# A change to a kernel

A Trainium2 kernel in raw Bass. Each change is traced through the code before it is run; then its result is given, and at the end why.

## The inputs

From the reference program:

~~~python
kernel_name = 'mk_gnn_preln_d2_gnn_r8_8da96c'
~~~

The reference program's inputs, by name, type and shape:

~~~text
x: float32 [1250, 512]
src: int32 [21250]
dst: int32 [21250]
edge_attr_20: float32 [21250, 20]
edge_attr_3: float32 [21250, 3]
edge_weight: float32 [21250]
L0_gnn_W_in2f_s: float32 [128, 128]
L0_gnn_W_in2f_v: float32 [128, 128]
L0_gnn_Wf1: float32 [20, 128]
L0_gnn_bf1: float32 [128]
L0_gnn_Wf2: float32 [128, 768]
L0_gnn_bf2: float32 [768]
L0_gnn_W1_s: float32 [256, 128]
L0_gnn_W1_v: float32 [256, 128]
L0_gnn_W2_s: float32 [128, 128]
L0_gnn_W2_v: float32 [128, 128]
L1_gnn_W1: float32 [128, 512]
L1_gnn_b1: float32 [128]
L1_gnn_W2: float32 [64, 128]
L1_gnn_b2: float32 [64]
L1_gnn_Wd1: float32 [128, 64]
L1_gnn_bd1: float32 [128]
L1_gnn_Wd2: float32 [256, 128]
L1_gnn_bd2: float32 [256]
L1_gnn_Wd3: float32 [512, 256]
L1_gnn_bd3: float32 [512]
~~~

## The kernel

This version passes the check below. Parts that the changes do not touch are left out, as marked.

~~~python
from contextlib import ExitStack
import numpy as np
import concourse.bass as bass
import concourse.mybir as mybir
F32 = mybir.dt.float32
BF16 = mybir.dt.bfloat16
F16 = mybir.dt.float16
I32 = mybir.dt.int32
U32 = mybir.dt.uint32
F32R = mybir.dt.float32r
ALU = mybir.AluOpType
ACT = mybir.ActivationFunctionType
AX_X = mybir.AxisListType.X
P = 128
N = 1250
NB = (N + P - 1) // P
NPAD = NB * P
LAST = N - (NB - 1) * P
E = 21250
EP, EC = 125, 170
SW = 64
SB = NPAD // SW
HALF = NPAD // 2
GT = 3
GROUPS = 62
NT = GROUPS * GT
assert NT >= (E + SB * (P - 1)) // P and GROUPS % 2 == 0
NTX = NT + 3 * GT
D = 512
C = 128
RBF = 20
RW = 32
CO, SRCL, KEYS, KEYD, DST = 20, 24, 25, 26, 27
NOBODY = 2000.0
Y0 = float(1.0 / np.sqrt(4.0 * np.pi))
Y1 = float(np.sqrt(3.0 / (4.0 * np.pi)))
EPS = 1e-5
UPPER = -(1 << 12)
UN = 2 * GT
TW = NTX + NTX % 2
BC = 10
BATCHES = EC // BC
assert BATCHES % 2 == 1 and EC % BC == 0
def gnn_kernel(nc, a, out):
    ctx = ExitStack()
    with ctx:
        def sem(name):
            return ctx.enter_context(nc.semaphore(name))
        def keep(name, shape, dt):
            return ctx.enter_context(nc.sbuf_tensor(name, shape, dt))
        rec_dram = nc.dram_tensor("rec_dram", [E + 1, RW], F32).ap()
        node_dram = nc.dram_tensor("node_dram", [NPAD, D], F32).ap()
        AGG = keep("AGG", [P, SB, D], F32)
        AT = keep("AT", [P, SB, HALF], F32)
        X = keep("X", [P, NB, D], F32)
        EIDX = keep("EIDX", [P, NTX], U32)
        FLUSH = keep("FLUSH", [1, NT // UN], I32)
        BLOCK = keep("BLOCK", [1, NT + 1], I32)
# ... lines 59 to 87 left out
def spread(ap, axis, n):
    shape = list(ap.shape)
    shape[axis] = n
    return ap.broadcast_to(shape)
class Chain:
    def __init__(self, engine, semaphore):
        self.engine, self.semaphore, self.count = engine, semaphore, 0
    def link(self, instruction):
        self.count += 1
        instruction.then_inc(self.semaphore, 1)
        self.engine.wait_ge(self.semaphore, self.count)
def prologue(nc, a, k):
    AGG, AT, X, EIDX, FLUSH = k["AGG"], k["AT"], k["X"], k["EIDX"], k["FLUSH"]
# ... lines 101 to 103 left out
    with ExitStack() as ctx:
        def sb(name, shape, dt):
            return ctx.enter_context(nc.sbuf_tensor("sort_" + name, shape, dt))
        def ps(name, shape, dt=F32):
            return ctx.enter_context(nc.psum_tensor("sort_" + name, shape, dt))
        def sem(name):
            return ctx.enter_context(nc.semaphore("sort_" + name))
        REC = sb("REC", [EP, EC, RW], F32)
# ... lines 112 to 124 left out
        MASK = maskflat.rearrange("p (b c) -> p b c", b=SB)
        scanflat = AGG[:, :, :].rearrange("p b d -> p (b d)")[0:EP, 0:SB * EC]
        SCAN = scanflat.rearrange("p (b c) -> p b c", b=SB)
# ... lines 128 to 164 left out
        H = spare[:, 0:2 * D].rearrange("p (i d) -> p i d", i=2)
        HT = spare[:, 2 * D:4 * D].rearrange("p (i c n) -> p i c n", i=2, c=4)
        GS = spare[:, 4 * D:6 * D].rearrange("p (i d) -> p i d", i=2)
# ... lines 168 to 219 left out
        def _(sp):
            sp.dma_start(srci[:, :], a["src"].rearrange("(p c) -> p c", p=EP)).then_inc(s_edges, 16)
            sp.dma_start(dsti[:, :], a["dst"].rearrange("(p c) -> p c", p=EP)).then_inc(s_edges, 16)
            sp.dma_start(dirs[:, :, :], a["edge_attr_3"].rearrange("(p c) i -> p c i", p=EP)).then_inc(s_dirs, 16)
            sp.dma_start(rcut[:, :], a["edge_weight"].rearrange("(p c) -> p c", p=EP)).then_inc(s_dirs, 16)
            sp.wait_ge(s_xzero, 1)
            sp.dma_start(X[:, 0:NB - 1, :],
                         a["x"][0:(NB - 1) * P, :].rearrange("(b p) d -> p b d", p=P)).then_inc(s_x, 16)
            sp.dma_start(X[0:LAST, NB - 1, :], a["x"][(NB - 1) * P:N, :]).then_inc(s_x, 16)
            for i, name in enumerate(("W_in2f_s", "W_in2f_v")):
                sp.dma_start(win[:, i, :], a["L0_gnn_" + name]).then_inc(s_raw, 16)
            sp.dma_start(w1raw[:, :], a["L1_gnn_W1"]).then_inc(s_raw, 16)
            sp.dma_start(w2raw[:, :], a["L1_gnn_W2"]).then_inc(s_raw, 16)
            for i in range(2):
                sp.dma_start(wd1raw[:, i, :], a["L1_gnn_Wd1"]).then_inc(s_raw, 16)
            sp.dma_start(wd2raw[:, :, :], a["L1_gnn_Wd2"].rearrange("(j p) n -> p j n", p=P)).then_inc(s_raw, 16)
            sp.dma_start(wd3raw[:, :, :], a["L1_gnn_Wd3"].rearrange("(j p) n -> p j n", p=P)).then_inc(s_raw, 16)
            sp.dma_start(wf2raw, a["L0_gnn_Wf2"][:, 0:D]).then_inc(s_raw, 16)
            for i in range(3):
                sp.dma_start(bf2r[i:i + 1, :], a["L0_gnn_bf2"][0:D].rearrange("(o n) -> o n", o=1)).then_inc(s_raw, 16)
            for b in range(NB):
                sp.wait_ge(s_gc, b + 1)
                sp.dma_start(node_dram[b * P:(b + 1) * P, :], GS[:, b % 2, :]).then_inc(s_gout[b % 2], 16)
            sp.wait_ge(s_rec, 1)
            sp.dma_start(rec_dram[1:E + 1, :].rearrange("(p c) w -> p c w", p=EP), REC[:, :, :]).then_inc(s_recs, 16)
            sp.dma_start(rec_dram[0:1, :], rec0[:, :]).then_inc(s_recs, 16)
            for i in range(2):
                sp.wait_ge(s_gout[i], 16 * (NB // 2))
            sp.wait_ge(s_recs, 32)
        @block.scalar
        def _(act):
# ... lines 251 to 275 left out
            def normalise(b):
                if b >= 2:
                    act.wait_ge(s_ht, b - 1)
                act.activation(H[:, b % 2, :], X[:, b, :], ACT.Relu, bias=shift[:, b:b + 1],
                               scale=rstd[:, b:b + 1]).then_inc(s_h, 1)
            def turned(b):
                act.wait_ge(s_ht, b + 1)
                if b >= 2:
                    act.wait_ge(s_g, b - 1)
                act.copy(HT[:, b % 2, :, :].rearrange("p c n -> p (c n)"), psT[:, b % 2, :]).then_inc(s_htc, 1)
            normalise(0)
            normalise(1)
# ... lines 288 to 297 left out
            for n, dst in enumerate((k["w1T"][:, :, :].rearrange("p c n -> p (c n)"), None,
                                     k["wd3T"][:, 0, :], k["wd3T"][:, 1, :])):
                act.wait_ge(s_wt, n + 1)
                if dst is not None:
                    act.copy(dst, psW[:, :]).then_inc(s_wtc, 1)
                else:
                    act.copy(k["w2T"][:, :], psW[:, 0:SW])
                    act.copy(k["wd1T"][:, :], psW[:, P:2 * P])
                    act.copy(k["wd2T"][:, :], psW[:, 2 * P:4 * P]).then_inc(s_wtc, 1)
            def scale_lanes(n, r):
                act.wait_ge(s_lane, n + 1)
                act.activation(lpart[:, r, :, :], lhot[:, r, :, :], ACT.Copy, scale=partno[0:EP, :]).then_inc(s_part, 1)
# ... lines 310 to 315 left out
        def _(pool):
            chain = Chain(pool, p_chain)
            pool.memset(X[:, NB - 1, :], 0.0).then_inc(s_xzero, 1)
            pool.memset(wf1[:, :, :], 0.0).then_inc(s_xzero, 1)
            pool.memset(k["epsc"][:, :], EPS)
            pool.memset(k["halfc"][:, :], 0.5)
            pool.memset(zeros[:, :], 0.0)
            pool.memset(ones3[:, :], 1.0)
            pool.memset(REC[:, :, DST + 1:RW], 0.0)
            chain.link(pool.memset(rec0[:, :], 0.0))
            chain.link(pool.memset(rec0[:, SRCL:KEYD + 1], NOBODY))
            pool.iota(iotab[:, :], [[1, SB]], base=0, channel_multiplier=0, allow_small_or_imprecise_dtypes=True)
            pool.iota(colno[:, :], [[1, EC]], base=1, channel_multiplier=0, allow_small_or_imprecise_dtypes=True)
            pool.iota(partno[:, :], [[0, 1]], base=0, channel_multiplier=1, allow_small_or_imprecise_dtypes=True)
            pool.iota(tcol[:, :], [[1, NT + 1]], base=0, channel_multiplier=0, allow_small_or_imprecise_dtypes=True)
            pool.iota(k["iota64"][:, :], [[1, SW]], base=0, channel_multiplier=0, allow_small_or_imprecise_dtypes=True)
            pool.iota(k["iotah"][:, :], [[1, HALF]], base=0, channel_multiplier=0, allow_small_or_imprecise_dtypes=True)
            chain.link(pool.memset(onesf[:, :], 1.0))
            chain.link(pool.affine_select(out=ident[:, :], in_=onesf[:, :], compare_op=ALU.is_equal, fill=0.0, base=0,
                                          pattern=[[-1, P]], channel_multiplier=1))
            pool.affine_select(out=upper[:, :], in_=onesf[:, :], compare_op=ALU.is_ge, fill=0.0, base=-1,
                               pattern=[[1, P]], channel_multiplier=-1).then_inc(s_const, 1)
            pool.wait_ge(s_const, 1)
            pool.sem_inc(s_iden, 1)
            pool.iota(steps[:, :, :], [[1, TW], [0, BC]], base=0, channel_multiplier=0,
                      allow_small_or_imprecise_dtypes=True).then_inc(s_steps, 1)
            pool.wait_ge(s_pos, 1)
            pool.memset(AT[:, :, :], 0.0).then_inc(p_zero, 1)
            pool.wait_ge(s_le, 1)
            for i in range(2):
                pool.wait_ge(s_gout[i], 16 * (NB // 2))
            pool.wait_ge(s_bias, 1)
            pool.memset(AGG[:, :, :], 0.0).then_inc(p_zero, 1)
            pool.wait_ge(p_zero, 2)
        @block.vector
        def _(dve):
# ... lines 352 to 356 left out
            link(dve.tensor_scalar(tmpi[:, :], srci[:, :], SW - 1, None, ALU.bitwise_and))
            dve.tensor_scalar(hi[:, :], dsti[:, :], float(HALF), None, ALU.is_ge).then_inc(v_chain, 1)
            chain.count += 1
            dve.tensor_copy(REC[:, :, SRCL], tmpi[:, :]).then_inc(v_chain, 1)
            chain.count += 1
            link(dve.tensor_copy(REC[:, :, DST].bitcast(U32), dsti[:, :]))
            dve.scalar_tensor_tensor(out=REC[:, :, KEYS], in0=hi[:, :], scalar=float(SW), in1=REC[:, :, SRCL],
                                     op0=ALU.mult, op1=ALU.add)
            dve.scalar_tensor_tensor(out=REC[:, :, KEYD], in0=hi[:, :], scalar=-float(HALF), in1=dsti[:, :],
                                     op0=ALU.mult, op1=ALU.add)
            dve.wait_ge(s_iden, 1)
# ... lines 368 to 415 left out
            link(dve.tensor_tensor(le, spread(tcol[:, :].rearrange("p (t o) -> p t o", o=1), 2, SB - 1),
                                   spread(incl[0:1, 0:SB - 1].rearrange("p (o b) -> p o b", o=1), 1, NT + 1), ALU.is_ge))
            link(dve.tensor_reduce(blkt[:, 1:NT + 2], le, AX_X, ALU.add))
            dve.sem_inc(s_le, 1)
            link(dve.tensor_scalar(blkt[:, 0:1], blkt[:, 1:2], 0.0, None, ALU.add))
            link(dve.memset(blkt[:, NT + 1:NT + 2], float(SB)))
            link(dve.tensor_tensor(neq[:, :], blkt[:, 0:NT + 1], blkt[:, 1:NT + 2], ALU.not_equal))
            for u in range(UN):
                last = dve.tensor_scalar(bits[:, :, u], neq[:, 0:NT].rearrange("p (i u) -> p i u", u=UN)[:, :, u],
                                         float(1 << u), None, ALU.mult)
            link(last)
            link(dve.tensor_reduce(mask[:, :], bits[:, :, :], AX_X, ALU.add))
            dve.tensor_copy(FLUSH[:, :], mask[:, :])
            dve.tensor_copy(k["BLOCK"][:, :], blkt[:, 0:NT + 1])
            dve.wait_ge(s_raw, 16 * 12)
            link(dve.tensor_copy(w2p.rearrange("p (k h f) -> p h f k", k=2, h=2),
# ... lines 432 to 453 left out
            def one_hots(n, r):
                dve.wait_ge(s_hotfree, n + 1)
                cols = bass.ds(BC * n, BC)
                dve.tensor_tensor(lhot[:, r, :, :], steps[0:EP, 0:P, :],
                                  spread(lane[:, cols].rearrange("p (o c) -> p o c", o=1), 1, P),
                                  ALU.is_equal).then_inc(s_lane, 1)
                dve.tensor_tensor(thot[:, r, :, :], steps[0:EP, :, :],
                                  spread(tile[:, cols].rearrange("p (o c) -> p o c", o=1), 1, TW), ALU.is_equal)
                dve.wait_ge(s_lane, n + 1)
                dve.tensor_tensor(lcol[:, r, :, :], lhot[:, r, :, :],
                                  spread(colno[0:EP, cols].rearrange("p (o c) -> p o c", o=1), 1, P),
                                  ALU.mult).then_inc(s_hot, 1)
# ... lines 466 to 473 left out
        def _(pe):
            pe.wait_ge(s_cnt, 1)
            pe.wait_ge(s_iden, 1)
            pe.matmul(psC[0:EP, 0:SB], upper[0:EP, 0:EP], cnt[:, :], start=True, stop=True)
            pe.matmul(psC[:, SB:2 * SB], onesf[0:EP, :], cnt[:, :], start=True, stop=True).then_inc(s_tot, 1)
            def transposes(b):
                pe.wait_ge(s_h, b + 1)
                if b >= 2:
                    pe.wait_ge(s_htc, b - 1)
                h = H[:, b % 2, :]
                hv = h[:, C:D].rearrange("p (c i) -> p i c", i=3)
                pe.transpose(psT[:, b % 2, 0:P], h[:, 0:C], ident[:, :])
                for i in range(3):
                    last = pe.transpose(psT[:, b % 2, P * (i + 1):P * (i + 2)], hv[:, i, :], ident[:, :])
                last.then_inc(s_ht, 1)
            pe.wait_ge(s_raw, 16 * 12)
            transposes(0)
            for b in range(NB):
                if b + 1 < NB:
                    transposes(b + 1)
                pe.wait_ge(s_htc, b + 1)
                if b >= 2:
                    pe.wait_ge(s_gc, b - 1)
                for c in range(4):
                    last = pe.matmul(psG[:, b % 2, P * c:P * (c + 1)], HT[:, b % 2, c, :], win[:, min(c, 1), :],
                                     start=True, stop=True)
                last.then_inc(s_g, 1)
            wd1v = wd1raw[:, :, :].rearrange("p i n -> p (i n)")
            jobs = [
                [(w1raw[:, P * j:P * j + P], P * j, P) for j in range(4)],
                [(w2raw[:, :], 0, SW), (wd1v, P, P), (wd2raw[:, 0, :], 2 * P, P), (wd2raw[:, 1, :], 3 * P, P)],
                [(wd3raw[:, j, 0:P], P * j, P) for j in range(4)],
                [(wd3raw[:, j, P:2 * P], P * j, P) for j in range(4)],
            ]
            for n, job in enumerate(jobs):
                if n:
                    pe.wait_ge(s_wtc, n)
                for src, at, rows in job:
                    last = pe.transpose(psW[:, at:at + rows], src, ident[0:rows, 0:rows])
                last.then_inc(s_wt, 1)
            pe.matmul(psE[:, 0:2 * TW], zeros[0:1, 0:P], zeros[0:1, 0:2 * TW], start=True, stop=False,
                      skip_group_check=True).then_inc(s_hotfree, 2)
            def place(n, r):
                pe.wait_ge(s_hot, n + 1)
                pe.wait_ge(s_part, n + 1)
                for c in range(BC):
                    pe.matmul(psE[:, 0:TW], lpart[:, r, :, c], thot[:, r, :, c], start=False, stop=False,
                              skip_group_check=True)
                    last = pe.matmul(psE[:, TW:2 * TW], lcol[:, r, :, c], thot[:, r, :, c], start=False, stop=False,
                                     skip_group_check=True)
                last.then_inc(s_hotfree, 1)
            with pe.Fori(0, BATCHES // 2) as i:
                for r in range(2):
                    place(2 * i + r, r)
            place(BATCHES - 1, 0)
            pe.matmul(psE[:, 0:2 * TW], zeros[0:1, 0:P], zeros[0:1, 0:2 * TW], start=False, stop=True,
                      skip_group_check=True).then_inc(s_perm, 1)
def edge_loop(nc, k):
    AGG, AT, EIDX, FLUSH, BLOCK = k["AGG"], k["AT"], k["EIDX"], k["FLUSH"], k["BLOCK"]
# ... lines 533 to 535 left out
    with ExitStack() as ctx:
        def sb(name, shape, dt):
            return ctx.enter_context(nc.sbuf_tensor("loop_" + name, shape, dt))
        def ps(name, shape, dt=F32):
            return ctx.enter_context(nc.psum_tensor("loop_" + name, shape, dt))
        def sem(name):
            return ctx.enter_context(nc.semaphore("loop_" + name))
# ... lines 543 to 556 left out
        khot = sb("khot", [P, 2, GT, P], BF16)
        dhot = sb("dhot", [P, 2, GT, HALF], BF16)
        along = sb("along", [P, 2, GT, C], F32)
        prod = sb("prod", [P, 2, 6, C], F32)
        zrow = sb("zrow", [1, D], BF16)
        zerof = sb("zerof", [P, D], F32)
        psW = ps("psW", [P, 2, D])
        psZ = ps("psZ", [P, D])
        psF = ps("psF", [P, D])
        psA = ps("psA", [P, D])
        psN = ps("psN", [P, 2, D])
        staged = sem("staged")
        rec_in = [sem(f"rec_in{q}") for q in range(2)]
# ... lines 570 to 582 left out
        keys_ready = sem("keys_ready")
        shot_ready = sem("shot_ready")
        along_begun = sem("along_begun")
        along_x = sem("along_x")
        along_ready = sem("along_ready")
        w_ready = sem("w_ready")
        prod_done = sem("prod_done")
        summed = sem("summed")
        copied = sem("copied")
        flushed = sem("flushed")
        counts_copied = sem("counts_copied")
        counts_flushed = sem("counts_flushed")
        zeroed = sem("zeroed")
        pool_turn = sem("pool_turn")
        block = ctx.enter_context(nc.Block())
        @block.gpsimd
        def _(pool):
            def gather_rec(q):
                for j in range(GT):
                    pool.indirect_dma_start(out=rec[:, q, j, :], out_offset=None, in_=rec_dram,
                                            in_offset=bass.IndirectOffsetOnAxis(ap=stage[:, q, j:j + 1], axis=0)
                                            ).then_inc(rec_in[q], 16)
            def gather_node(q):
                for j in range(GT):
                    pool.indirect_dma_start(out=node[:, q, j, :], out_offset=None, in_=node_dram,
                                            in_offset=bass.IndirectOffsetOnAxis(
                                                ap=rec[:, q, j, DST:DST + 1].bitcast(U32), axis=0)
                                            ).then_inc(node_in[q], 16)
            pool.wait_ge(staged, 1)
            gather_rec(0)
            pool.wait_ge(staged, 2)
            gather_rec(1)
            pool.wait_ge(rec_in[0], 16 * GT)
            gather_node(0)
            with pool.Fori(0, GROUPS // 2) as i:
                for q in range(2):
                    s = 2 * i + q
                    pool.wait_ge(rec_in[1 - q], 16 * GT * (i + 1 + q))
                    pool.wait_ge(prod_done, GT * s + 1)
                    pool.sem_inc(pool_turn, 1)
                    gather_node(1 - q)
                    pool.wait_ge(staged, s + 3)
                    pool.wait_ge(keys_ready, s + 1)
                    pool.wait_ge(shot_ready, s + 1)
                    pool.wait_ge(along_ready, s + 1)
                    pool.wait_ge(rec_turned, s + 1)
                    pool.wait_ge(node_in[q], 16 * GT * (i + 1))
                    pool.sem_inc(pool_turn, 1)
                    gather_rec(q)
            for q in range(2):
                pool.wait_ge(rec_in[q], 16 * GT * (GROUPS // 2 + 1))
            pool.wait_ge(node_in[0], 16 * GT * (GROUPS // 2 + 1))
        @block.scalar
        def _(act):
            def attributes():
                for j in range(GT):
                    rows = slice(RW * j, RW * j + RBF)
                    last = act.copy(fT[rows, :], psF[rows, 0:P])
                last.then_inc(fT_ready, 1)
            def soften(n):
                act.wait_ge(z_ready, n + 1)
                act.wait_ge(h_added, n + 1)
                act.activation(absz[:, :], psZ[:, 0:GT * P], ACT.Abs, bias=bf1c[:, 0:1]).then_inc(abs_done, 1)
                act.activation(relz[:, :], psZ[:, 0:GT * P], ACT.Relu, bias=bf1c[:, 0:1]).then_inc(z_used, 1)
                act.wait_ge(abs_done, n + 1)
                act.activation(expz[:, :], absz[:, :], ACT.Exp, scale=-1.0).then_inc(exp_done, 1)
                act.wait_ge(exp_done, n + 1)
                act.activation(logz[:, :], expz[:, :], ACT.Ln, bias=halfc[:, 0:1], scale=0.5).then_inc(soft_done, 1)
            def upper(q, n):
                act.wait_ge(h_cut, n + 1)
                act.copy(hu[:, q, :], hcut[:, :]).then_inc(hu_ready, 1)
            def factors(q, n, tiles):
                act.wait_ge(hot_ready, n + 1)
                for j in tiles:
                    for c in range(4):
                        last = act.activation(shot[:, q, j, c, :], hot[:, q, j, :], ACT.Copy,
                                              scale=rec[:, q, j, CO + c:CO + c + 1])
                if tiles[-1] == GT - 1:
                    last.then_inc(shot_ready, 1)
            def begin_along(q):
                for j in range(GT):
                    last = act.activation(along[:, q, j, :], node[:, q, j, C:2 * C], ACT.Copy,
                                          scale=rec[:, q, j, CO + 1:CO + 2])
                last.then_inc(along_begun, 1)
            def empty(t):
                b = act.value_load(BLOCK[0:1, bass.ds(t, 1)], min_val=0, max_val=SB - 1)
                act.wait_ge(summed, t + 1)
                act.copy(AT[:, bass.ds(b, 1), 0:D].rearrange("p o d -> p (o d)"), psN[:, 0, :])
                act.copy(AT[:, bass.ds(b, 1), D:HALF].rearrange("p o d -> p (o d)"),
                         psN[:, 1, 0:HALF - D]).then_inc(counts_copied, 1)
                act.wait_ge(counts_copied, t + 1)
                act.copy(psN[:, 0, :], zerof[:, :])
                act.copy(psN[:, 1, 0:HALF - D], zerof[:, 0:HALF - D]).then_inc(counts_flushed, 1)
            def flush(t, ended):
                with act.If(ended > 0):
                    empty(t)
                with act.Else():
                    act.wait_ge(summed, t + 1)
                    act.sem_inc(counts_copied, 1)
                    act.sem_inc(counts_flushed, 1)
            act.preload_act_table_set("natural_log_exp_and_others")
            act.wait_ge(zeroed, 3)
            act.wait_ge(rec_turned, 1)
            attributes()
            soften(0)
            upper(0, 0)
            act.wait_ge(node_in[0], 16 * GT)
            begin_along(0)
            factors(0, 0, (0, 1, 2))
            act.wait_ge(rec_turned, 2)
            act.wait_ge(z_ready, 1)
            attributes()
            with act.Fori(0, GROUPS // 2) as i:
                for q in range(2):
                    s = 2 * i + q
                    if q == 0:
                        ends = act.value_load(FLUSH[0:1, bass.ds(i, 1)], min_val=0, max_val=(1 << UN) - 1)
                    flush(UN * i + GT * q, (ends >> (GT * q)) & 1)
                    soften(s + 1)
                    factors(1 - q, s + 1, (0,))
                    upper(1 - q, s + 1)
                    flush(UN * i + GT * q + 1, (ends >> (GT * q + 1)) & 1)
                    factors(1 - q, s + 1, (1,))
                    act.wait_ge(node_in[1 - q], 16 * GT * (i + 1 + q))
                    begin_along(1 - q)
                    flush(UN * i + GT * q + 2, (ends >> (GT * q + 2)) & 1)
                    act.wait_ge(rec_turned, s + 3)
                    attributes()
                    factors(1 - q, s + 1, (2,))
            empty(NT)
        @block.vector
        def _(dve):
            def number(q, n):
                dve.tensor_copy(stage[:, q, :], EIDX[:, bass.ds(GT * n, GT)]).then_inc(staged, 1)
            def hots(q, n):
                dve.tensor_tensor(hot[:, q, :, :], spread(iota64[:, :].rearrange("p (o w) -> p o w", o=1), 1, GT),
                                  spread(rec[:, q, :, SRCL:SRCL + 1], 2, SW), ALU.is_equal).then_inc(hot_ready, 1)
            def keys(q):
                for j in range(GT):
                    dve.tensor_scalar(khot[:, q, j, :], iotah[:, 0:P], rec[:, q, j, KEYS:KEYS + 1], None, ALU.is_equal)
                    last = dve.tensor_scalar(dhot[:, q, j, :], iotah[:, :], rec[:, q, j, KEYD:KEYD + 1], None,
                                             ALU.is_equal)
                last.then_inc(keys_ready, 1)
            def add_hidden(n, first=False):
                dve.wait_ge(soft_done, n + 1)
                dve.wait_ge(z_used, n + 1)
                if not first:
                    dve.wait_ge(hr_ready, n)
                dve.tensor_tensor(hsum[:, :], relz[:, :], logz[:, :], ALU.add).then_inc(h_added, 1)
                dve.wait_ge(h_added, n + 2)
                if not first:
                    dve.wait_ge(hu_ready, n)
                dve.tensor_scalar(hcut[:, :].bitcast(I32), hsum[:, :].bitcast(I32), UPPER, None,
                                  ALU.bitwise_and).then_inc(h_cut, 1)
            def rest(q, n):
                dve.wait_ge(h_cut, n + 1)
                dve.tensor_tensor(hr[:, q, :], hsum[:, :], hcut[:, :], ALU.subtract).then_inc(hr_ready, 1)
            def end_along(q, n):
                dve.wait_ge(along_begun, n + 1)
                for i in (1, 2):
                    for j in range(GT):
                        if i == 2:
                            dve.wait_ge(along_x, GT * n + j + 1)
                        last = dve.scalar_tensor_tensor(out=along[:, q, j, :], in0=node[:, q, j, C * (1 + i):C * (2 + i)],
                                                        scalar=rec[:, q, j, CO + 1 + i:CO + 2 + i],
                                                        in1=along[:, q, j, :], op0=ALU.mult, op1=ALU.add)
                        if i == 1:
                            last.then_inc(along_x, 1)
                last.then_inc(along_ready, 1)
            def products(q, j, r):
                xs = spread(node[:, q, j, 0:C].rearrange("p (o f) -> p o f", o=1), 1, 2)
                dve.tensor_tensor(prod[:, r, 0:2, :], psW[:, r, 0:2 * C].rearrange("p (k f) -> p k f", k=2), xs, ALU.mult)
                dve.tensor_tensor(prod[:, r, 2, :], psW[:, r, 2 * C:3 * C], along[:, q, j, :], ALU.mult)
                xv = node[:, q, j, C:D].rearrange("p (i f) -> p i f", i=3)
                wd = spread(psW[:, r, 3 * C:4 * C].rearrange("p (o f) -> p o f", o=1), 1, 3)
                dve.tensor_tensor(prod[:, r, 3:6, :], wd, xv, ALU.mult).then_inc(prod_done, 1)
            def empty(t):
                b = dve.value_load(BLOCK[0:1, bass.ds(t, 1)], min_val=0, max_val=SB - 1)
                dve.wait_ge(summed, t + 1)
                dve.tensor_copy(AGG[:, bass.ds(b, 1), :].rearrange("p o d -> p (o d)"), psA[:, :]).then_inc(copied, 1)
                dve.wait_ge(copied, t + 1)
                dve.memset(psA[:, :], 0.0).then_inc(flushed, 1)
            def flush(t, ended):
                with dve.If(ended > 0):
                    empty(t)
                with dve.Else():
                    dve.wait_ge(summed, t + 1)
                    dve.sem_inc(copied, 1)
                    dve.sem_inc(flushed, 1)
            dve.memset(zrow[:, :], 0.0).then_inc(zeroed, 1)
            dve.memset(fT[:, :], 0.0).then_inc(zeroed, 1)
            dve.memset(zerof[:, :], 0.0).then_inc(zeroed, 1)
            number(0, 0)
            number(1, 1)
            dve.sem_inc(prod_done, 1)
            dve.sem_inc(h_added, 1)
            dve.wait_ge(rec_in[0], 16 * GT)
            number(0, 2)
# ... lines 781 to 785 left out
            with dve.Fori(0, GROUPS // 2) as i:
                for q in range(2):
                    s = 2 * i + q
                    for j in range(GT):
                        u = GT * q + j
                        t = UN * i + u
                        if u == 0:
                            ends = dve.value_load(FLUSH[0:1, bass.ds(i, 1)], min_val=0, max_val=(1 << UN) - 1)
                        if j == 0:
                            dve.wait_ge(along_ready, s + 1)
                        dve.wait_ge(w_ready, t + 1)
                        products(q, j, u % 2)
                        flush(t, (ends >> u) & 1)
                        if j == GT - 1:
                            end_along(1 - q, s + 1)
                        if j == 0:
                            dve.wait_ge(rec_in[1 - q], 16 * GT * (i + 1 + q))
                            hots(1 - q, s + 1)
                            number(1 - q, s + 3)
                        if j == 1:
                            add_hidden(s + 1)
                            rest(1 - q, s + 1)
                            keys(1 - q)
            empty(NT)
        @block.tensor
        def _(pe):
            def turn(q):
                pe.transpose(psF[0:GT * RW, 0:P], rec[:, q, :, :].rearrange("p j w -> p (j w)"),
                             ident[:, :]).then_inc(rec_turned, 1)
            def z():
                for j in range(GT):
                    last = pe.matmul(psZ[:, P * j:P * (j + 1)], wf1[:, j, :], fT[:, :], start=True, stop=True)
                last.then_inc(z_ready, 1)
            def filter_(q, j, r):
                pe.matmul(psW[:, r, :], ones3[:, :], bias3[:, :], start=True, stop=False)
                cols = slice(P * j, P * (j + 1))
                pe.matmul(psW[:, r, :], hu[:, q, cols], w2u[:, :], start=False, stop=False)
                pe.matmul(psW[:, r, :], hu[:, q, cols], w2r[:, :], start=False, stop=False)
                pe.matmul(psW[:, r, :], hr[:, q, cols], w2u[:, :], start=False, stop=True).then_inc(w_ready, 1)
            def open_sums(start, stop):
                pe.matmul(psA[:, :], zrow[:, 0:P], zrow[:, :], start=start, stop=stop, skip_group_check=True)
                pe.matmul(psN[:, 0, :], zrow[:, 0:P], zrow[:, :], start=start, stop=stop, skip_group_check=True)
                return pe.matmul(psN[:, 1, 0:HALF - D], zrow[:, 0:P], zrow[:, 0:HALF - D], start=start, stop=stop,
                                 skip_group_check=True)
            def add(dst, left, right):
                return pe.matmul(dst, left, right, start=False, stop=False, skip_group_check=True)
            def sums(q, j, r):
                def to(kind):
                    return psA[:, SW * kind:SW * (kind + 1)]
                add(to(0), prod[:, r, 0, :], shot[:, q, j, 0, :])
                add(psA[:, SW * 2:SW * 5], prod[:, r, 1, :], shot[:, q, j, 1:4, :].rearrange("p c w -> p (c w)"))
                add(to(1), prod[:, r, 2, :], hot[:, q, j, :])
                for i in range(3):
                    add(to(5 + i), prod[:, r, 3 + i, :], shot[:, q, j, 0, :])
            def counts(q, j):
                add(psN[:, 0, :], khot[:, q, j, :], dhot[:, q, j, 0:D])
                add(psN[:, 1, 0:HALF - D], khot[:, q, j, :], dhot[:, q, j, D:HALF]).then_inc(summed, 1)
            pe.wait_ge(zeroed, 2)
            open_sums(True, False).then_inc(summed, 1)
            pe.wait_ge(rec_in[0], 16 * GT)
            turn(0)
            pe.wait_ge(fT_ready, 1)
            z()
            pe.wait_ge(rec_in[1], 16 * GT)
            turn(1)
            pe.wait_ge(hu_ready, 1)
            pe.wait_ge(hr_ready, 1)
            filter_(0, 0, 0)
            with pe.Fori(0, GROUPS // 2) as i:
                for q in range(2):
                    s = 2 * i + q
                    for j in range(GT):
                        u = GT * q + j
                        t = UN * i + u
                        if j == 0:
                            pe.wait_ge(fT_ready, s + 2)
# ... lines 862 to 866 left out
                            turn(q)
                            pe.wait_ge(hu_ready, s + 2)
                            pe.wait_ge(hr_ready, s + 2)
                        pe.wait_ge(prod_done, t + 1)
                        filter_(q if j < GT - 1 else 1 - q, (j + 1) % GT, (u + 1) % 2)
                        if j == 0:
                            pe.wait_ge(keys_ready, s + 1)
                            pe.wait_ge(shot_ready, s + 1)
                        pe.wait_ge(prod_done, t + 2)
                        pe.wait_ge(flushed, t + 1)
                        sums(q, j, u % 2)
                        pe.wait_ge(counts_flushed, t + 1)
                        counts(q, j)
            pe.wait_ge(flushed, NT + 1)
            pe.wait_ge(counts_flushed, NT + 1)
            open_sums(False, True)
def epilogue(nc, out, k):
    AGG, AT, X, ident, onesf = k["AGG"], k["AT"], k["X"], k["ident"], k["onesf"]
    w1s, w1v, w2s, w2v = k["w1s"], k["w1v"], k["w2s"], k["w2v"]
    w1T, w2T, wd1T, wd2T, wd3T = k["w1T"], k["w2T"], k["wd1T"], k["wd2T"], k["wd3T"]
    b1c, b2c, bd1c, bd2c, bd3r, epsc, halfc = (k[n] for n in ("b1c", "b2c", "bd1c", "bd2c", "bd3r", "epsc", "halfc"))
    COLS = [(0, 512), (512, 512), (1024, 256)]
    OF = [range(0, 4), range(4, 8), range(8, 10)]
    TAIL = HALF - D
    CUT = 384
    CHUNKS = [range(0, NB // 2), range(NB // 2, NB)]
    with ExitStack() as ctx:
        def sb(name, shape, dt):
            return ctx.enter_context(nc.sbuf_tensor("end_" + name, shape, dt))
        def sem(name):
            return ctx.enter_context(nc.semaphore("end_" + name))
        ST = sb("ST", [P, NPAD], F32)
        VT = sb("VT", [P, 3, NPAD], F32)
# ... lines 900 to 906 left out
        H = sb("H", [P, 2, D], F32)
        dsum = sb("dsum", [P, HALF], F32)
        dinv = sb("dinv", [P, NPAD], F32)
        dcol = sb("dcol", [P, NB], F32)
        YO = sb("YO", [P, 2, D], F32)
        swap = sb("swap", [P, NB, HALF], F32)
        A = AT[:, :, :].rearrange("p (n two) c -> p n (two c)", two=2)
        agg = AGG[:, :, :].rearrange("p b d -> p (b d)")
        HT = agg[:, 0:4 * NPAD].rearrange("p (c n) -> p c n", c=4)
# ... lines 916 to 921 left out
        Z = absS[0:SW, :]
        SC = relS[:, :]
        bank = [ctx.enter_context(nc.psum_tensor(f"end_bank{i}", [P, D], F32)) for i in range(8)]
        SBANK, VBANK = bank[0:3], (bank[3], bank[6], bank[7], bank[2], bank[0], bank[1])
        XBANK = bank[4:6]
        TBANK, GBANK = (bank[1], bank[3]), (bank[0], bank[2])
# ... lines 928 to 958 left out
        def _(sp):
            sp.wait_ge(loops, 1)
            sp.dma_start(swap[0:SW, :, :], AT[SW:P, 0::2, :]).then_inc(swapped, 16)
            sp.dma_start(swap[SW:P, :, :], AT[0:SW, 1::2, :]).then_inc(swapped, 16)
            for b in range(NB):
                sp.wait_ge(y3_in, b + 1)
                rows = P if b < NB - 1 else LAST
                sp.dma_start(out[b * P:b * P + rows, :], YO[0:rows, b % 2, :]).then_inc(s_out[b % 2], 16)
            for i in range(2):
                sp.wait_ge(s_out[i], 16 * (NB // 2))
        @block.gpsimd
        def _(pool):
            chain = Chain(pool, pool_chain)
            pool.wait_ge(loops, 1)
            chain.link(pool.tensor_tensor(dsum[:, CUT:HALF], AT[:, 0, CUT:HALF], AT[:, 1, CUT:HALF], ALU.add))
            for b in range(2, SB):
                chain.link(pool.tensor_tensor(dsum[:, CUT:HALF], dsum[:, CUT:HALF], AT[:, b, CUT:HALF], ALU.add))
            pool.sem_inc(sum_pool, 1)
        @block.tensor
        def _(pe):
            def sums(kind, c0, n):
                return AGG[:, c0 // SW:(c0 + n) // SW, SW * kind:SW * (kind + 1)]
            for m, (c0, w) in enumerate(COLS):
                pe.matmul(SBANK[m][:, 0:w], w1s[:, 0, :], sums(0, c0, w), start=True, stop=False)
                pe.matmul(SBANK[m][:, 0:w], w1s[:, 1, :], sums(1, c0, w), start=False, stop=True).then_inc(s_mm, 1)
            def vectors(m):
                c0, w = COLS[m]
                pe.wait_ge(s_in, 3)
                for i in range(3):
                    n = 3 * m + i
                    if n >= 6:
                        pe.wait_ge(v_in, n - 5)
                    v = VBANK[n % 6]
                    pe.matmul(v[:, 0:w], w1v[:, 0, :], sums(2 + i, c0, w), start=True, stop=False)
                    pe.matmul(v[:, 0:w], w1v[:, 1, :], sums(5 + i, c0, w), start=False, stop=True).then_inc(v_mm, 1)
            def degrees():
                pe.wait_ge(sum_dve, 1)
                pe.wait_ge(sum_pool, 1)
                pe.wait_ge(v_in, 9)
                for hf in range(2):
                    rows = slice(SW * hf, SW * hf + SW)
                    pe.matmul(bank[1 + 2 * hf][:, :], onesf[rows, :], dsum[rows, 0:D], start=True, stop=True)
                    pe.matmul(bank[2 * hf][:, 0:TAIL], onesf[rows, :], dsum[rows, D:HALF], start=True, stop=True)
                    for d in range(NB // 2):
                        last = pe.matmul(bank[2 * hf][:, TAIL + d:TAIL + d + 1], dsum[rows, d * P:(d + 1) * P],
                                         onesf[rows, 0:1], start=True, stop=True)
                last.then_inc(deg_mm, 1)
# ... lines 1006 to 1024 left out
            def transposes(b):
                pe.wait_ge(h_ok, b + 1)
                if b >= 2:
                    pe.wait_ge(trc, b - 1)
                for c in range(4):
                    last = pe.transpose(TBANK[b % 2][:, P * c:P * (c + 1)], H[:, b % 2, P * c:P * (c + 1)], ident[:, :])
                last.then_inc(tr, 1)
# ... lines 1032 to 1044 left out
            def neighbours(banks, left, rows, m, done):
                c0, w = COLS[m]
                for b in range(NB):
                    last = pe.matmul(banks[m][0:rows, 0:w], left[:, b, :], A[:, b, c0:c0 + w],
                                     start=(b == 0), stop=(b == NB - 1))
                last.then_inc(done, 1)
            def second(m):
                pe.wait_ge(l1_in, m + 1)
                for b in OF[m]:
                    if b >= 2:
                        pe.wait_ge(g2_in, b - 1)
                    pe.matmul(GBANK[b % 2][:, 0:SW], H1T[:, b * P:(b + 1) * P], w2T[:, :], start=True,
                              stop=True).then_inc(g2_mm, 1)
# ... lines 1058 to 1066 left out
            def decode1(m):
                c0, w = COLS[m]
                pe.wait_ge(l2_in, m + 1)
                pe.matmul(Y1BANK[m][:, 0:w], wd1T[0:SW, :], Z[:, c0:c0 + w], start=True, stop=True).then_inc(y1_mm, 1)
            def decode2(m):
                c0, w = COLS[m]
                pe.wait_ge(y1_in, m + 1)
                for n in range(2):
                    if m:
                        pe.wait_ge(y2_in, 2 * m + n - 1)
                    pe.matmul(Y2BANK[n][:, 0:w], wd2T[:, P * n:P * n + P], Y1T[:, c0:c0 + w], start=True,
                              stop=True).then_inc(y2_mm, 1)
            def decode3(m):
                pe.wait_ge(y2_in, 2 * m + 2)
                for b in OF[m]:
                    if b >= 3:
                        pe.wait_ge(y3_in, b - 2)
                    y, cols = Y3BANK[b % 3], slice(b * P, (b + 1) * P)
                    pe.matmul(y[:, :], Y2T[:, 0, cols], wd3T[:, 0, :], start=True, stop=False)
                    pe.matmul(y[:, :], Y2T[:, 1, cols], wd3T[:, 1, :], start=False, stop=True).then_inc(y3_mm, 1)
            pe.wait_ge(g2_in, NB)
            neighbours(L2BANK, N2, SW, 0, l2_mm)
# ... lines 1089 to 1101 left out
        def _(act):
# ... lines 1103 to 1112 left out
            for c0, w in COLS:
                for i in range(3):
                    act.wait_ge(v_mm, n + 1)
                    act.copy(VT[:, i, c0:c0 + w], VBANK[n % 6][:, 0:w]).then_inc(v_in, 1)
                    n += 1
            act.wait_ge(sum_dve, 1)
            act.wait_ge(sum_pool, 1)
            act.wait_ge(swapped, 32)
            act.copy(AT[0:SW, 1::2, :], swap[0:SW, :, :]).then_inc(restored, 1)
            act.wait_ge(deg_mm, 1)
            for hf in range(2):
                last = act.activation(dcol[:, NB // 2 * hf:NB // 2 * (hf + 1)], bank[2 * hf][:, TAIL:TAIL + NB // 2], ACT.Sqrt)
            last.then_inc(dcol_sqrt, 1)
            for hf in range(2):
                at = HALF * hf
                act.activation(dinv[:, at:at + D], bank[1 + 2 * hf][:, :], ACT.Sqrt)
                last = act.activation(dinv[:, at + D:at + HALF], bank[2 * hf][:, 0:TAIL], ACT.Sqrt)
            last.then_inc(row_sqrt, 1)
            def deviations(m):
                blocks = slice(CHUNKS[m][0], CHUNKS[m][-1] + 1)
                act.wait_ge(var_ok, m + 1)
                act.activation(std[:, blocks], mv[:, blocks, 1], ACT.Sqrt, bias=epsc[:, 0:1]).then_inc(std_ok, 1)
                act.wait_ge(ln_ok, m + 1)
            def normalise(b):
                if b == CHUNKS[1][0]:
                    deviations(1)
                if b >= 2:
                    act.wait_ge(tr, b - 1)
                act.activation(H[:, b % 2, :], X[:, b, :], ACT.Relu, bias=shift[:, b:b + 1],
                               scale=rstd[:, b:b + 1]).then_inc(h_ok, 1)
            def turned(b):
                act.wait_ge(tr, b + 1)
                act.copy(HT[:, :, b * P:(b + 1) * P],
                         TBANK[b % 2][:, :].rearrange("p (c n) -> p c n", c=4)).then_inc(trc, 1)
            deviations(0)
# ... lines 1148 to 1159 left out
            def first_out(m):
                c0, w = COLS[m]
                act.wait_ge(l1_scaled, m + 1)
                act.activation(H1T[:, c0:c0 + w], SC[:, c0:c0 + w], ACT.Relu, bias=b1c[:, 0:1]).then_inc(l1_in, 1)
            def second_in(m):
                for b in OF[m]:
                    act.wait_ge(g2_mm, b + 1)
                    act.activation(N2[:, b, :], GBANK[b % 2][:, 0:SW], ACT.Copy, scale=dcol[:, b:b + 1]).then_inc(g2_in, 1)
# ... lines 1168 to 1173 left out
            def second_out(m):
                c0, w = COLS[m]
                act.wait_ge(l2_scaled, m + 1)
                act.activation(Z[:, c0:c0 + w], SC[0:SW, c0:c0 + w], ACT.Identity, bias=b2c[0:SW, 0:1]).then_inc(l2_in, 1)
            def decoded(m):
                c0, w = COLS[m]
                act.wait_ge(y1_mm, m + 1)
                act.activation(Y1T[:, c0:c0 + w], Y1BANK[m][:, 0:w], ACT.Relu, bias=bd1c[:, 0:1]).then_inc(y1_in, 1)
                for n in range(2):
                    act.wait_ge(y2_mm, 2 * m + n + 1)
                    act.activation(Y2T[:, n, c0:c0 + w], Y2BANK[n][:, 0:w], ACT.Relu,
                                   bias=bd2c[:, n:n + 1]).then_inc(y2_in, 1)
# ... lines 1186 to 1192 left out
        def _(dve):
            chain = Chain(dve, v_chain)
            for b in range(SB):
                hf = b * SW // HALF
                rows = slice(SW * hf, SW * hf + SW)
                col = b * SW - HALF * hf
# ... lines 1199 to 1204 left out
            def update(b):
                x = XBANK[b % 2]
                dve.wait_ge(x_mm, b + 1)
                dve.tensor_tensor(X[:, b, 0:C], x[:, 0:C], X[:, b, 0:C], ALU.add)
                xv = X[:, b, C:D].rearrange("p (d i) -> p i d", i=3)
                dve.tensor_tensor(xv, x[:, C:D].rearrange("p (i d) -> p i d", i=3), xv, ALU.add).then_inc(x_new, 1)
                dve.wait_ge(x_new, b + 1)
                return dve.bn_stats(stats[:, b, :], X[:, b, :])
            def variances(m):
                for b in CHUNKS[m]:
                    last = dve.bn_aggr(mv[:, b, :], stats[:, b, :])
                last.then_inc(var_ok, 1)
            def scales(m):
                blocks = slice(CHUNKS[m][0], CHUNKS[m][-1] + 1)
                dve.wait_ge(std_ok, m + 1)
                chain.link(dve.reciprocal(rstd[:, blocks], std[:, blocks]))
                dve.scalar_tensor_tensor(out=shift[:, blocks], in0=mv[:, blocks, 0], scalar=-1.0, in1=rstd[:, blocks],
                                         op0=ALU.mult, op1=ALU.mult).then_inc(ln_ok, 1)
# ... lines 1223 to 1258 left out
_INS = ["x", "src", "dst", "edge_attr_20", "edge_attr_3", "edge_weight",
# ... lines 1260 to 1263 left out
def kernel(**inputs):
# ... lines 1265 to 1270 left out
    for name in _INS:
        v = _np.ascontiguousarray(inputs[name])
        arrays[f"in_{name}_dram"] = v
        args[name] = nc.dram_tensor(f"in_{name}_dram", v.shape, _mybir.dt.from_np(v.dtype), kind="ExternalInput").ap()
    out = nc.dram_tensor("out_0_dram", (N, D), _mybir.dt.float32, kind="ExternalOutput").ap()
# ... lines 1276 to 1279 left out
~~~

## The check

Each version is built for the chip and then run in the instruction-level simulator with its race detector on. The run must end, and the outputs must be finite and agree with the reference within bounds. A version can fail by a data race, a semaphore race, a deadlock, NaN or inf, wrong values, a read of memory that it has not written, or a refusal by the build. The simulator fills memory that was never written with NaN and refuses most reads of bytes that still belong to an earlier tile. The race detector takes semaphore waits and drains, with what follows from them, as order. Queue order serves between TensorE's matmuls and transposes, except in the row-tile case below; on another engine it does not order a compute instruction's write after an earlier compute instruction's read, whatever the distance. It also counts as data races, when nothing orders them, two engines on one PSUM bank and 32-partition quadrant, reads included; two matmuls from different row tiles of one tiling mode into one bank and quadrant; and two Pool instructions in which different Q7 cores both read or both write the same 16 partitions, the cores being counted from each operand's start partition. A wait on an engine's compute instruction covers its earlier compute instructions. Most reads of SBUF or PSUM bytes last written under another tensor's name are refused, padding included.

## Change 1, to the kernel above

~~~diff
--- before.py
+++ after.py
@@ -666,7 +666,7 @@
                 last.then_inc(along_begun, 1)
             def empty(t):
                 b = act.value_load(BLOCK[0:1, bass.ds(t, 1)], min_val=0, max_val=SB - 1)
-                act.wait_ge(summed, t + 1)
+                act.wait_ge(summed, t + 2)
                 act.copy(AT[:, bass.ds(b, 1), 0:D].rearrange("p o d -> p (o d)"), psN[:, 0, :])
                 act.copy(AT[:, bass.ds(b, 1), D:HALF].rearrange("p o d -> p (o d)"),
                          psN[:, 1, 0:HALF - D]).then_inc(counts_copied, 1)
@@ -677,7 +677,6 @@
                 with act.If(ended > 0):
                     empty(t)
                 with act.Else():
-                    act.wait_ge(summed, t + 1)
                     act.sem_inc(counts_copied, 1)
                     act.sem_inc(counts_flushed, 1)
             act.preload_act_table_set("natural_log_exp_and_others")
@@ -699,6 +698,7 @@
                         ends = act.value_load(FLUSH[0:1, bass.ds(i, 1)], min_val=0, max_val=(1 << UN) - 1)
                     flush(UN * i + GT * q, (ends >> (GT * q)) & 1)
                     soften(s + 1)
+                    act.wait_ge(summed, GT * s + 2)
                     factors(1 - q, s + 1, (0,))
                     upper(1 - q, s + 1)
                     flush(UN * i + GT * q + 1, (ends >> (GT * q + 1)) & 1)
@@ -758,7 +758,7 @@
                 dve.tensor_tensor(prod[:, r, 3:6, :], wd, xv, ALU.mult).then_inc(prod_done, 1)
             def empty(t):
                 b = dve.value_load(BLOCK[0:1, bass.ds(t, 1)], min_val=0, max_val=SB - 1)
-                dve.wait_ge(summed, t + 1)
+                dve.wait_ge(summed, t + 2)
                 dve.tensor_copy(AGG[:, bass.ds(b, 1), :].rearrange("p o d -> p (o d)"), psA[:, :]).then_inc(copied, 1)
                 dve.wait_ge(copied, t + 1)
                 dve.memset(psA[:, :], 0.0).then_inc(flushed, 1)
@@ -766,7 +766,6 @@
                 with dve.If(ended > 0):
                     empty(t)
                 with dve.Else():
-                    dve.wait_ge(summed, t + 1)
                     dve.sem_inc(copied, 1)
                     dve.sem_inc(flushed, 1)
             dve.memset(zrow[:, :], 0.0).then_inc(zeroed, 1)
@@ -794,11 +793,13 @@
                         if j == 0:
                             dve.wait_ge(along_ready, s + 1)
                         dve.wait_ge(w_ready, t + 1)
+                        dve.wait_ge(summed, t + 1)
                         products(q, j, u % 2)
                         flush(t, (ends >> u) & 1)
                         if j == GT - 1:
                             end_along(1 - q, s + 1)
                         if j == 0:
+                            dve.wait_ge(summed, t + 2)
                             dve.wait_ge(rec_in[1 - q], 16 * GT * (i + 1 + q))
                             hots(1 - q, s + 1)
                             number(1 - q, s + 3)
@@ -841,7 +842,7 @@
                 add(psN[:, 0, :], khot[:, q, j, :], dhot[:, q, j, 0:D])
                 add(psN[:, 1, 0:HALF - D], khot[:, q, j, :], dhot[:, q, j, D:HALF]).then_inc(summed, 1)
             pe.wait_ge(zeroed, 2)
-            open_sums(True, False).then_inc(summed, 1)
+            open_sums(True, False).then_inc(summed, 2)
             pe.wait_ge(rec_in[0], 16 * GT)
             turn(0)
             pe.wait_ge(fT_ready, 1)
~~~

### Trace

1. The diff in order.
 - ACT `empty(t)`: `summed` threshold goes from t+1 to t+2 (`psN`, `AT`).
 - ACT `Else`: the wait on `summed` is removed before the two `sem_inc`s (`counts_copied`, `counts_flushed`).
 - ACT loop: new wait `summed >= GT*s+2` after `soften`, before `factors` tile 0 (`shot`).
 - DVE `empty(t)`: t+1 becomes t+2 (`psA`, `AGG`).
 - DVE `Else`: the wait is removed (`copied`, `flushed`).
 - DVE loop: new waits `summed >= t+1` before `products` (`prod`) and, at j==0, `t+2` before `hots` (`hot`).
 - PE: `open_sums` adds 2 to `summed`.

2. Meaning of the count. `counts` adds 1 per tile, so with tiles 0..k done `summed` is 2+k+1 = k+3. `empty(t)` at t+2 needs tiles 0..t-1, as t+1 did before. For t=0 it is 2, met by the opening. For `empty(NT)`, 188 = 2+186, which the last tile reaches. An increment of 2 from a matmul also occurs at `.then_inc(s_hotfree, 2)`, so the form is not new.

3. Does `products` overwrite a slot still read? Tile t writes `prod[:, t%2]`, last read by `sums` of tile t-2. `dve.wait_ge(summed, t + 1)` means tiles 0..t-2 are done: t=0 and t=1 are met by the opening, t=2 needs 3 (tile 0), t=185 needs 186 (tile 183). Closed by that wait.

4. Are `hot` and `khot` safe? At t=3s, `hots(1-q)` overwrites the half read by tiles up to 3s-1. `summed >= 3s+2` means exactly those are done. `keys(1-q)` follows at j==1, behind the same wait.

5. `shot` and `along` on ACT: `factors(1-q, s+1, (0,))` follows `act.wait_ge(summed, GT * s + 2)`, tiles 0..3s-1 done. `begin_along` comes later and inherits this, and the products that read the old `along` precede those sums through `prod_done`. Closed.

6. Deadlock? The new ACT wait needs tile 3s-1, whose `counts` needs `counts_flushed >= 3s`, given by ACT's flush(3s-1) in the previous trip. The DVE wait at j==0 needs the same tile, whose flushes on both engines are issued earlier. No new cycle appears in the printed lines.

7. What did the removed `Else` waits also hold? Take DVE with a block boundary at t, j==0: `empty(t)` ends in `dve.memset(psA...).then_inc(flushed, 1)`. At t+1 the `Else` does `dve.sem_inc(flushed, 1)`. Before, its wait required tile t summed, and PE sums that tile only after `pe.wait_ge(flushed, t + 1)`, so the memset had completed. That order is now gone unless another wait supplies it.

8. Waits between that memset and the `sem_inc` at t+1: `summed >= t+2` (tiles to t-1), `rec_in`, `w_ready >= t+2`, `summed >= t+2` again. PE issues the filter for tile t+1 after `prod_done >= t+1` (products to t-1) and before waiting on `flushed`, so `w_ready` does not cover the memset. No DVE wait on a later DVE instruction lies between; `hots`, `number` and `products` only increment. The Trainium skill's PSUM page says a sequencer-only instruction waits for prior ones to be dispatched, not completed. So the `sem_inc` may land first.

9. Consequence with t=9 (j==0) as a possible boundary: `flushed` is 9; PE waits for 10. Either the memset or flush(10)'s `sem_inc` can bring it to 10. One wait can be met by different increments, and PE may then add into `psA` while DVE clears it.

10. Other places. On DVE, j==1 to j==2 closes through `dve.wait_ge(h_added, n + 2)`, a wait on a later DVE instruction; j==2 to j==0 closes through `along_x`. On ACT, j==0 to j==1 closes through `abs_done` in `soften`. ACT j==1 to j==2 has only `hot_ready` and `node_in`, which do not follow the `psN` clearing copies, so `counts_flushed` has the same fault. `copied` and `counts_copied` are waited on inside `empty`, so they stay sound.

11. Is the path reached? There are about 20 block ends over 186 tiles. The data decide their residues mod 3, but residue 0 (DVE) or residue 1 (ACT) followed by an `Else` is very likely. The buffer counts all hold; the lost order is on the flush semaphores. The semaphore ambiguity comes ahead of the `psA` conflict that would follow from it. The forecast is a semaphore race on `flushed` or `counts_flushed`, with a data race on `psA`/`psN` as the second reading.

Verdict before the run: it fails with a semaphore race (chance of passing: 24 in 100).

### Result

The version failed with a semaphore race.

~~~text
SemaphoreRace: DVE (I-1637) increments semaphore 166:loop_flushed from 10 to 11 and is not ordered after PE (I-1858)'s wait for it >= 10, which can be met by DVE (I-1576) (incremented it to 10) and also by this update: on hardware the wait may pass after either.
~~~

## Trying a fix

Steps 7 to 10 found this fault. The memset of `empty(9)`, I-1576, brings `loop_flushed` to 10; the `Else` of tile 10, I-1637, brings it to 11. PE's I-1858 is the wait of tile 9. Each `empty` must wait for its own clearing, on DVE and ACT.

~~~diff
--- before.py
+++ after.py
@@ -674,4 +674,5 @@
                 act.copy(psN[:, 0, :], zerof[:, :])
                 act.copy(psN[:, 1, 0:HALF - D], zerof[:, 0:HALF - D]).then_inc(counts_flushed, 1)
+                act.wait_ge(counts_flushed, t + 1)
             def flush(t, ended):
                 with act.If(ended > 0):
@@ -763,4 +764,5 @@
                 dve.wait_ge(copied, t + 1)
                 dve.memset(psA[:, :], 0.0).then_inc(flushed, 1)
+                dve.wait_ge(flushed, t + 1)
             def flush(t, ended):
                 with dve.If(ended > 0):
~~~

Flushes 0 to t give t+1 on either semaphore, so each new wait is met by the engine's own clearing and cannot deadlock. Every later `sem_inc` then follows the increments that PE's wait counts. The `Else` branches stay free of `summed`. The remaining risk is another order that the removed waits supplied; the printed buffers and counts such as `keys_ready` seem covered by `h_added`, `abs_done` and the new `summed` waits, so passing is likely. Chance of passing: 87 in 100.

The patched version passed the check.

The pass confirms that the order on `flushed` and `counts_flushed` holds with both new waits; neither was run alone, and the patched version was not run on a chip. The patch cures the fault: the `Else` branches still skip `summed`, as the change intended. What it gives up: at a block end DVE or ACT issues nothing further until its own clearing has landed. The printed lines show no other place to mend.

## Why change 1 failed

By the race detector's rule, an increment that a wait did not count is safe when it is ordered after that wait, or after the increments that the wait counted. Before the change the first held: at t=10 the `Else` waited for `summed` 11 = 1 + 10, so tile 9 was summed and PE's wait had passed.

A chip is at risk too (not run): by the Trainium skill's PSUM page, a sequencer instruction waits only for dispatch of earlier ones. PE could therefore add into `psA` before or during its clearing, losing sums or colliding.

The trace in hindsight. Steps 7 to 9 decided it: the lost `Else` wait, the missing cover from `w_ready`, and t=9 with PE's wait for 10. Step 10 leaves out one ACT pair: from j==2 to the next j==0, `rec_turned` and `factors` also give no wait on the clearing copies, so residue 2 is exposed besides residue 1.

The failing run settles that the unordered step on `flushed` is reached at tile 9's wait. It does not test `counts_flushed`, the trace's second fault. The patched version puts a wait inside ACT's `empty`, behind the clearing copies, and so covers both ACT residues. Step 9 took t=9 only as a possible boundary; step 11 estimated, from about 20 ends over 186 tiles, that an exposed residue is very likely.

To carry over. When a wait is moved or dropped before an increment of a semaphore, check that each increment which a consumer's wait does not count is still ordered after that wait or after the increments that the wait counts.
